# A change to a kernel

A Trainium2 kernel in raw Bass. Each change is traced through the code before it is run; then its result is given, and at the end why.

## The inputs

From the reference program:

~~~python
kernel_name = 'mk_metaformer_d1_conv_nchw1024_d4a4d3'
~~~

The reference program's inputs, by name, type and shape:

~~~text
x: float32 [1, 1024, 64, 64]
L0_conv_log_A: float32 [64]
L0_conv_dt_w: float32 [1, 64]
L0_conv_dt_b: float32 [1]
L0_conv_ln_w: float32 [64, 64]
L0_conv_ln_b: float32 [64, 64]
L0_ffn_in_proj_w: float32 [4096, 1024]
L0_ffn_conv1d_w: float32 [2048, 1, 4]
L0_ffn_conv1d_bias: float32 [2048]
L0_ffn_x_proj_w: float32 [96, 2048]
L0_ffn_dt_proj_w: float32 [2048, 64]
L0_ffn_dt_proj_bias: float32 [2048]
L0_ffn_A_log: float32 [2048, 16]
L0_ffn_D: float32 [2048]
L0_ffn_conv1d_b_w: float32 [2048, 1, 4]
L0_ffn_conv1d_b_bias: float32 [2048]
L0_ffn_x_proj_b_w: float32 [96, 2048]
L0_ffn_dt_proj_b_w: float32 [2048, 64]
L0_ffn_dt_proj_b_bias: float32 [2048]
L0_ffn_A_b_log: float32 [2048, 16]
L0_ffn_D_b: float32 [2048]
L0_ffn_out_proj_w: float32 [1024, 2048]
~~~

## The kernel

This version passes the check below. Parts that the changes do not touch are left out, as marked.

~~~python
from contextlib import ExitStack
import concourse.bass as bass
from concourse import mybir
F32 = mybir.dt.float32
ALU = mybir.AluOpType
ACT = mybir.ActivationFunctionType
P = 128
C = 1024
HW = 4096
ROW = 64
NT = HW // P
KT = C // P
DI = 2048
DB = DI // P
NS = 16
R = 64
XO = R + 2 * NS
T = 512
NCH = HW // T
TB = T // P
TAPS = 4
HALO = TAPS - 1
G = 4
NG = NS // G
NOUT = 6
PN = [0, 3, 6, 9]
VN = [n for n in range(NS) if n not in PN]
NV, NP = len(VN), len(PN)
NW = 4
# ... lines 30 to 48 left out
    def sb(self, name, shape):
        return self.stack.enter_context(self.nc.sbuf_tensor(f"{self.stage}_{name}", shape, F32))
# ... lines 51 to 57 left out
def stage_channel_norm(nc, passed, xn, ident, mean_w, mean_ps, x_d):
    NX = 3
    FULL, LEFT = NT // NX, NT % NX
    with Scope(nc, "n1") as sc:
# ... lines 62 to 75 left out
        def _(pool):
            nc.gpsimd.memset(ident[:], 0.0).then_inc(const_ready, 1)
            pool.wait_ge(const_ready, 1)
            nc.gpsimd.affine_select(out=ident[:], in_=ident[:], compare_op=ALU.not_equal, fill=1.0, base=0,
# ... lines 80 to 95 left out
        def _(pe):
# ... lines 97 to 99 left out
            def transpose(j, i):
                pe.wait_ge(x_loaded[i], (j + 1) * LOAD)
                pe.wait_ge(normalised, j * NX + i + 1)
                for k in range(KT):
                    last = nc.tensor.matmul(xt[:, i, k * P:(k + 1) * P], xin[:, i, k], ident[:], is_transpose=True,
                                            start=(k % 4 == 0), stop=(k % 4 == 3))
                last.then_inc(transposed, 1)
# ... lines 107 to 122 left out
        def _(dve):
            def statistics(j, i):
                dve.wait_ge(transposed, j * NX + i + 1)
                for h in range(2):
                    last = nc.vector.bn_stats(stats[:, i, h], xt[:, i, h * 512:(h + 1) * 512])
                last.then_inc(chain, 1)
# ... lines 129 to 158 left out
def stage_pixel_variance(nc, xn, mean_w, mean_ps, rstd2):
    with Scope(nc, "n2") as sc:
# ... lines 161 to 189 left out
        def _(pe):
# ... lines 191 to 194 left out
            with pe.Fori(0, NT // 2) as j:
                for s in range(2):
                    pe.wait_ge(squared, j * 2 + s + 1)
                    for h in range(2):
                        last = nc.tensor.matmul(var_ps[:, h * 512:(h + 1) * 512], mean_w[:],
                                                sq[:, s, h * 512:(h + 1) * 512], start=False, stop=False)
                    last.then_inc(summed, 1)
            for h in range(2):
                last = nc.tensor.matmul(var_ps[:, h * 512:(h + 1) * 512], zero[:, 0:P], zero[:], start=False, stop=True)
            last.then_inc(var_done, 1)
def stage_channel_scan(nc, passed, xn, ident, rstd2, mv, x_d, lnw_d, lnb_d, dtw_d, dtb_d, loga_d):
    with Scope(nc, "n3") as sc:
# ... lines 207 to 219 left out
        sp_done, decay_done, scan_done = sc.sem("sp_done"), sc.sem("decay_done"), sc.sem("scan_done")
# ... lines 221 to 240 left out
        def _(dve):
# ... lines 242 to 266 left out
            def scan(j):
                for s in range(2):
                    dve.wait_ge(decay_done, j * 2 + s + 3)
                    dve.wait_ge(added, j * 2 + s + 1)
                    nc.vector.tensor_tensor_scan(scanned[:, s], decay[:, s], xn[:, ds(j * (2 * C) + s * C, C)], 0.0,
                                                 ALU.mult, ALU.add).then_inc(scan_done, 1)
                for s in range(2):
                    dve.wait_ge(scan_done, j * 2 + s + 3)
# ... lines 275 to 277 left out
                for s in range(2):
                    hold(dve, added, j * 2 + s + 3, passed)
                    for h in range(2):
                        last = nc.vector.bn_stats(stats[:, s, h], xn[:, ds(j * (2 * C) + s * C + h * 512, 512)])
                    last.then_inc(chain, 1)
# ... lines 283 to 302 left out
        def _(act):
# ... lines 304 to 309 left out
            act.sem_inc(scan_done, 2)
            with act.Fori(0, NT // 2) as j:
                for s in range(2):
                    act.wait_ge(relu_done, j * 2 + s + 1)
                    nc.scalar.activation(mag[:, s], dt_ps[:, s], ACT.Abs, bias=dtb[:]).then_inc(ab_done, 1)
# ... lines 315 to 317 left out
                for s in range(2):
                    act.wait_ge(ab_done, j * 4 + s + 3)
                    nc.scalar.activation(mag[:, s], mag[:, s], ACT.Ln, bias=1.0).then_inc(log_done, 1)
                for s in range(2):
                    act.wait_ge(par_loaded, 5 * LOAD)
                    act.wait_ge(sp_done, j * 2 + s + 1)
                    act.wait_ge(scan_done, j * 2 + s + 1)
# ... lines 325 to 327 left out
        def _(pe):
            def dt_rows(j, ahead):
                for s in range(2):
# ... lines 331 to 333 left out
                    for h in range(2):
                        last = nc.tensor.matmul(dt_ps[:, s, h * 512:(h + 1) * 512], row_w[:],
                                                xn[:, ds(j * (2 * C) + s * C + h * 512, 512)], start=True, stop=True)
                    last.then_inc(dt_done, 1)
            def transpose(j):
                for s in range(2):
                    pe.wait_ge(x_loaded[s], (j + 1) * LOAD)
                    pe.wait_ge(added, j * 2 + s + 1)
                    for k in range(KT):
                        last = nc.tensor.matmul(xt[:, s, k * P:(k + 1) * P], xin[:, s, k], ident[:], is_transpose=True,
                                                start=(k % 4 == 0), stop=(k % 4 == 3))
                    last.then_inc(transposed, 1)
# ... lines 346 to 351 left out
def stage_token_norm(nc, xn, ident, mv, hnT_d, x1T_d, x_pad_d):
    with Scope(nc, "n4") as sc:
# ... lines 354 to 356 left out
        zero = sc.sb("zero", [P, DB * NS])
# ... lines 358 to 390 left out
        def _(act):
# ... lines 392 to 394 left out
            with act.Fori(0, NT // 2) as j:
                for s in range(2):
                    act.wait_ge(stats_ready, 1)
                    act.wait_ge(hn_t, j * 2 + s + 1)
                    nc.scalar.activation(hn[:, s], xn[:, ds(j * (2 * C) + s * C, C)], ACT.Identity,
                                         bias=nmr[:, ds(j * 2 + s, 1)],
# ... lines 401 to 406 left out
        def _(pe):
            pe.sem_inc(hn_t, 2)
            pe.sem_inc(x_t, 2)
            with pe.Fori(0, NT // 2) as j:
                for s in range(2):
                    pe.wait_ge(x_moved, j * 2 + s + 1)
                    pe.wait_ge(x_copied, j * 2 + s + 1)
                    for k in range(KT):
                        last = nc.tensor.matmul(x_ps[:, s, k * P:(k + 1) * P], xs[:, s, k * P:(k + 1) * P], ident[:],
                                                is_transpose=True, start=(k % 4 == 0), stop=(k % 4 == 3))
                    last.then_inc(x_t, 1)
                    pe.wait_ge(normed, j * 2 + s + 1)
                    pe.wait_ge(hn_copied, j * 2 + s + 1)
                    for k in range(KT):
                        last = nc.tensor.matmul(hn_ps[:, s, k * P:(k + 1) * P], hn[:, s, k * P:(k + 1) * P], ident[:],
                                                is_transpose=True, start=(k % 4 == 0), stop=(k % 4 == 3))
                    last.then_inc(hn_t, 1)
        @block.sync
        def _(sp):
            for s in range(2):
                sp.sem_inc(hn_stored[s], LOAD)
                sp.sem_inc(x_stored[s], LOAD)
            sp.wait_ge(zero_ready, 1)
            for side in (0, HALO + HW):
                sp.dma_start(x_pad_d[:, side:side + HALO].rearrange("(b p) t -> p b t", p=P),
                             zero[:, 0:DB * HALO].rearrange("p (b t) -> p b t", t=HALO)).then_inc(zero_stored, LOAD)
            with sp.Fori(0, NT // 2) as j:
                for s in range(2):
                    sp.wait_ge(x_copied, j * 2 + s + 3)
                    sp.dma_start(x1_v[:, :, ds(j * (2 * P) + s * P, P)],
                                 x_out[:, s].rearrange("p (k t) -> p k t", t=P)).then_inc(x_stored[s], LOAD)
                    sp.wait_ge(hn_copied, j * 2 + s + 3)
                    sp.dma_start(hn_v[:, :, ds(j * (2 * P) + s * P, P)],
                                 hn_out[:, s].rearrange("p (k t) -> p k t", t=P)).then_inc(hn_stored[s], LOAD)
            sp.wait_ge(zero_stored, 2 * LOAD)
            for s in range(2):
                sp.wait_ge(x_stored[s], (NT // 2 + 1) * LOAD)
                sp.wait_ge(hn_stored[s], (NT // 2 + 1) * LOAD)
def stage_scan(nc, rev, ident, hnT_d, win_d, wx_d, wdt_d, convp_d, par_d, skip_d,
               x_pad_d, xc_d, z_d, bc_d, yT_d):
    name = "bwd" if rev else "fwd"
    first = rev
    with Scope(nc, name) as sc:
        hn = sc.sb("hn", [P, KT, T])
        win = sc.sb("win", [P, 2, KT, P])
        diag = sc.sb("diag", [P, 2, TAPS, P])
        wx = sc.sb("wx", [P, 2, XO])
        convp = sc.sb("convp", [P, 2, TAPS + 1])
        x = sc.sb("x", [P, 2, T + HALO])
        xc_out = sc.sb("xc_out", [P, 2, T])
        z_out = sc.sb("z_out", [P, 2, T])
        zero = sc.sb("zero", [P, T])
        proj = sc.sb("proj", [XO, T])
        bcast_b, bcast_c = sc.sb("bcast_b", [P, NS, T]), sc.sb("bcast_c", [P, NS, T])
        par, skip = sc.sb("par", [P, 2, 1 + NS]), sc.sb("skip", [P, 2, 1])
        wdt = sc.sb("wdt", [R, 2, P])
# ... lines 463 to 469 stand in the diff
        hc = sc.sb("hc", [P, NOUT, T])
        hs, hp = sc.sb("hs", [P, NP, T]), sc.sb("hp", [P, NP, T])
        y_out = sc.sb("y_out", [P, 2, TB, P])
        da = sc.ps("da", [P, 3, T])
        h = sc.ps("h", [P, 2, T])
        yT = sc.ps("yT", [P, TB, P])
        proj_ps = sc.ps("proj_ps", [P, T])
        misc = sc.ps("misc", [P, T])
        names = ("setup", "hn_loaded", "diag_done", "in_mm", "in_copied", "conv_mm", "xc_copied", "proj_mm",
                 "proj_closed", "proj_copied", "bc_stored", "dt_mm", "dt_read", "v_done", "abs_exp", "ln_done",
                 "aneg_step", "pre_step", "du_done", "ud_done", "exp_done", "w_done", "scan_done", "hc_done", "h_saved",
                 "hc_used", "hp_done", "hp_used", "yT_copied", "stored", "passed")
        S = {n: sc.sem(n) for n in names}
        b_loaded, c_loaded = [sc.sem(f"b_loaded{g}") for g in range(NG)], [sc.sem(f"c_loaded{g}") for g in range(NG)]
        a_in, p_in, b_in, win_in = ([sc.sem(f"{n}{s}") for s in range(2)] for n in ("a_in", "p_in", "b_in", "win_in"))
        NA = 3
        NPL = 3
        NB = 1
        SCR = 4 * NW - 3
        def t0(k):
            return (NCH - 1) * T - k * T if rev else k * T
        def col(k):
            return t0(k) + HALO
        def flip(ap):
            return ap[:, ::-1] if rev else ap
        last_col = 0 if rev else T - 1
        def h_slot(n):
            if n in PN:
                return hs[:, PN.index(n)]
            return h[:, VN.index(n) % 2]
        def state_at(j, s, end, n):
            if end and s == 1:
                return state[:, n:n + 1]
            return state[:, ds(j * (2 * NS) + (s + 1) * NS + n, 1)]
        def state_before(j, s, n):
            return state[:, ds(j * (2 * NS) + s * NS + n, 1)]
        x_at = 0 if rev else HALO
        tap_at = [HALO - k if rev else k for k in range(TAPS)]
        def chunks(eng, pair, between, prologue):
            prologue()
            with eng.Fori(0, DB // 2) as j:
                pair(eng, j, j, a=True, b=False)
            between()
            with eng.Fori(0, NCH - 1) as k:
                with eng.Fori(0, DB // 2 - 1) as j:
                    pair(eng, k * (DB // 2) + j, j, a=True, b=True, k=k)
                pair(eng, k * (DB // 2) + DB // 2 - 1, DB // 2 - 1, a=True, b=True, k=k, end=True)
            with eng.Fori(0, DB // 2 - 1) as j:
                pair(eng, (NCH - 1) * (DB // 2) + j, j, a=False, b=True, k=NCH - 1)
            pair(eng, NCH * (DB // 2) - 1, DB // 2 - 1, a=False, b=True, k=NCH - 1, end=True)
# ... lines 520 to 527 stand in the diff
        all_stores = base[False, True] + DB * stores[False, True]
        block = sc.block()
        @block.sync
        def _(sp):
            def load_win(s, db):
                sp.dma_start(win[:, s], win_d[ds(db, 1)].rearrange("o p k d -> (o p) k d")).then_inc(win_in[s], LOAD)
            def load_hn(k):
                sp.dma_start(hn[:], hnT_d.rearrange("(k p) t -> p k t", p=P)[:, :, ds(t0(k), T)]
                             ).then_inc(S["hn_loaded"], LOAD)
            def load_a(s, db, k, with_win=True):
                if first and with_win:
                    load_win(s, db)
                if first:
                    halo = x[:, s, T:T + HALO]
                    sp.dma_start(halo, x_pad_d[ds(db * P, P), ds(col(k) + T, HALO)]).then_inc(a_in[s], LOAD)
                else:
                    sp.dma_start(x[:, s], x_pad_d[ds(db * P, P), ds(t0(k), T + HALO)]).then_inc(a_in[s], LOAD)
                sp.dma_start(wx[:, s], wx_d[ds(db, 1)].rearrange("o p k -> (o p) k")).then_inc(a_in[s], LOAD)
                sp.dma_start(convp[:, s], convp_d[ds(db, 1)].rearrange("o p k -> (o p) k")).then_inc(a_in[s], LOAD)
            def load_p(s, u_, db):
                sp.dma_start(wdt[:, s], wdt_d[ds(db, 1)].rearrange("o p k -> (o p) k")).then_inc(p_in[s], LOAD)
                sp.dma_start(par[:, s], par_d[ds(db, 1)].rearrange("o p k -> (o p) k")).then_inc(p_in[s], LOAD)
                sp.dma_start(xc[:, s], xc_d[ds(u_, 1)].rearrange("o p k -> (o p) k")).then_inc(p_in[s], LOAD)
            def load_b(s, u_, db):
                sp.dma_start(skip[:, s], skip_d[ds(db, 1)].rearrange("o p k -> (o p) k")).then_inc(b_in[s], LOAD)
                if not first:
                    load_win(s, db)
            def broadcast(k, ub=None, hn_chunk=None):
                hold(sp, S["proj_copied"], k + 1, S["passed"])
                sp.dma_start(bc_d[ds(k, 1)].rearrange("o n t -> (o n) t"), proj[R:XO, :]).then_inc(S["bc_stored"], LOAD)
                hold(sp, S["bc_stored"], k * LOAD + LOAD, S["passed"])
                for c, g in ((0, 0), (0, 1), (1, 0), (0, 2), (1, 1), (0, 3), (1, 2), (1, 3)):
                    if hn_chunk is not None and (c, g) == (0, 2):
                        load_hn(hn_chunk)
                    if ub is not None and c == 0:
                        hold(sp, S["w_done"], ub * NS + g * G + G, S["passed"])
                    elif ub is not None:
                        in_v, in_p = (sum(n < (g + 1) * G for n in ns) for ns in (VN, PN))
                        hold(sp, S["hc_done"], ub * NV + in_v + 2, S["passed"])
                        hold(sp, S["hp_done"], ub * NP + in_p + NP, S["passed"])
                    dst, sem = ((bcast_b, b_loaded), (bcast_c, c_loaded))[c]
                    src = bc_d[ds(k, 1)][:, c * NS + g * G:c * NS + (g + 1) * G].rearrange("o n t -> (o n) t")
                    sp.dma_start(dst[:, g * G:(g + 1) * G], src.partition_broadcast(P)).then_inc(sem[g], LOAD)
            def pair(eng, m, j, a, b, k=None, end=False, more=True):
                n = stores[a, b]
                ma = a_pair(m, b)
                ka = 0 if not b else k + 1
                start = base[a, b] + (m * (2 * n) if b and a or not b else (m - (NCH - 1) * (DB // 2)) * (2 * n))
                for s in range(2):
                    if not b and first and not end:
                        hold(sp, S["in_mm"], ma * 2 + s + 1, S["passed"])
                        load_win(s, j * 2 + s + 2)
                for s in range(2):
                    db = j * 2 + s
                    ua, ub = ma * 2 + s, m * 2 + s
                    db2 = s if end else db + 2
                    nxt2 = b and (a or not end)
# ... lines 585 to 596 left out
                    if a and b and end and s == 0 and (more or not first):
# ... lines 598 to 603 left out
                    if a and b and end and s == 1:
# ... lines 605 to 613 left out
                    if b:
                        hold(sp, S["exp_done"], ub * NS + (2 * NS + 1), S["passed"])
                        hold(sp, S["ud_done"], ub + 3, S["passed"])
                    if nxt2 and a and (more or not end):
                        load_a(s, db2, ka + 1 if end else ka)
# ... lines 619 to 636 left out
            pair(sp, DB // 2 - 1, DB // 2 - 1, a=True, b=False, end=True)
            between()
            with sp.Fori(0, NCH - 2) as k:
                with sp.Fori(0, DB // 2 - 1) as j:
                    pair(sp, k * (DB // 2) + j, j, a=True, b=True, k=k)
                pair(sp, k * (DB // 2) + DB // 2 - 1, DB // 2 - 1, a=True, b=True, k=k, end=True)
            for k, a in ((NCH - 2, True), (NCH - 1, False)):
                with sp.Fori(0, DB // 2 - 1) as j:
                    pair(sp, k * (DB // 2) + j, j, a=a, b=True, k=k)
                pair(sp, (k + 1) * (DB // 2) - 1, DB // 2 - 1, a=a, b=True, k=k, end=True, more=False)
# ... lines 647 to 650 left out
        def _(pe):
            def dt_matmul(s, loads):
                pe.wait_ge(p_in[s], loads)
                nc.tensor.matmul(misc[:], wdt[:, s], proj[0:R, :], start=True, stop=True).then_inc(S["dt_mm"], 1)
            def in_proj(s, ma, m, chunk_loads, i0, i1, bank=misc[:]):
# ... lines 656 to 658 left out
                for i in range(i0, i1):
                    last = nc.tensor.matmul(bank, win[:, s, i], hn[:, i], start=(i == 0), stop=(i == KT - 1))
                if i1 == KT:
                    last.then_inc(S["in_mm"], 1)
            def convolution(s, ma, bank=misc[:]):
# ... lines 664 to 668 left out
                for i in range(TAPS):
                    last = nc.tensor.matmul(bank, diag[:, s, i], x[:, s, tap_at[i]:tap_at[i] + T], start=(i == 0),
                                            stop=(i == TAPS - 1))
                last.then_inc(S["conv_mm"], 1)
# ... lines 673 to 680 left out
                                 stop=True).then_inc(S["proj_closed"], 1)
            def pair(eng, m, j, a, b, k=None, end=False):
                ma = a_pair(m, b)
                if not b:
                    for s in range(2):
                        if first:
                            pe.wait_ge(S["in_copied"], ma * 2 + s + 1)
                            in_proj(s, ma, m, LOAD, 0, KT, bank=h[:, s])
                    for s in range(2):
                        pe.wait_ge(S["xc_copied"], ma * 2 + s + 1)
                        convolution(s, ma, bank=da[:, s])
                    for s in range(2):
                        projection(s, ma)
                    return
                for s in range(2):
                    ua, ub = ma * 2 + s, m * 2 + s
                    nxt = a or not (end and s == 1)
                    late = a and end and s == 1
                    hn_loads = (k + 2 if first else k + 1) * LOAD
                    with_in = a or not first
                    own_in = with_in and not (end and s == 1)
                    ahead_in = with_in and end and s == 0
                    for n in range(NS):
                        if nxt and n == (LATE if late else 0):
                            pe.wait_ge(S["dt_read"], ub + 1)
                            if late:
                                pe.wait_ge(S["proj_copied"], k + 2)
                                pe.wait_ge(S["xc_copied"], ua + 3)
                            elif a:
                                pe.wait_ge(S["xc_copied"], ua + 2)
                            elif not first:
                                pe.wait_ge(S["in_copied"], ub + 2)
                            dt_matmul(1 - s, (m + s) * (NPL * LOAD) + NPL * LOAD)
                            if late:
                                open_projection()
                        if own_in and IN <= n < IN + 4:
                            if n == IN:
                                pe.wait_ge(S["dt_read"], ub + 2)
                            in_proj(s, ma, m, hn_loads, 2 * (n - IN), 2 * (n - IN) + 2)
                        if ahead_in and IN2 <= n < IN2 + 4:
                            if n == IN2:
                                pe.wait_ge(S["in_copied"], (ua if first else ub) + 3)
                            in_proj(1, ma, m, hn_loads, 2 * (n - IN2), 2 * (n - IN2) + 2)
                        if a and n == (0 if late else 13 if end else CONV):
                            pe.wait_ge(S["in_copied"], (ua if first else ub) + (4 if end and s == 0 else 3))
                            if late:
                                pe.wait_ge(S["xc_copied"], ua + 2)
                            convolution(s, ma)
                        if a and not end and n == PROJ:
                            projection(s, ma)
                        if late and n == 4:
# ... lines 732 to 742 stand in the diff
                            if i == 0:
                                pe.wait_ge(S["yT_copied"], ub + 1)
# ... lines 745 to 760 stand in the diff
                dt_matmul(0, NPL * LOAD)
                open_projection()
            def prologue():
                pe.sem_inc(S["hc_used"], NOUT)
                pe.sem_inc(S["hp_used"], NP)
                pe.sem_inc(S["conv_mm"], 2)
                pe.wait_ge(S["setup"], 3)
                open_projection()
            chunks(pe, pair, between, prologue)
            close_projection()
        @block.scalar
# ... lines 772 to 778 stand in the diff
                    nc.scalar.activation(mag[:], v[:], ACT.Abs, bias=par[:, s, 0:1]).then_inc(S["abs_exp"], 1)
                    nc.scalar.activation(v[:], v[:], ACT.Relu, bias=par[:, s, 0:1]).then_inc(S["abs_exp"], 1)
                elif step == 1:
                    nc.scalar.activation(aneg[:, s], par[:, s, 1:1 + NS], ACT.Exp).then_inc(S["aneg_step"], 1)
                    act.wait_ge(S["abs_exp"], b_p1 * 3 - 1)
                    nc.scalar.activation(mag[:], mag[:], ACT.Exp, scale=-1.0).then_inc(S["abs_exp"], 1)
                    act.wait_ge(S["aneg_step"], b_p1 * 2 - 1)
                    nc.scalar.mul(aneg[:, s], aneg[:, s], -1.0).then_inc(S["aneg_step"], 1)
                elif step == 2:
                    act.wait_ge(S["abs_exp"], b_p1 * 3)
                    nc.scalar.activation(mag[:], mag[:], ACT.Ln, bias=1.0).then_inc(S["ln_done"], 1)
            def in_copy(s, ma, m, bank=misc[:]):
                act.wait_ge(S["in_mm"], (ma if first else m) * 2 + s + 1)
                if first:
                    act.wait_ge(a_in[s], (ma + 1) * (NA * LOAD))
                    out = x[:, s, x_at:x_at + T]
                else:
                    act.wait_ge(b_in[s], (m + 1) * (NB * LOAD))
                    out = z_out[:, s]
                nc.scalar.activation(out, bank, ACT.Copy).then_inc(S["in_copied"], 1)
            def xc_copy(s, ma, bank=misc[:]):
                act.wait_ge(a_in[s], (ma + 1) * (NA * LOAD))
                act.wait_ge(S["conv_mm"], ma * 2 + s + 3)
                nc.scalar.activation(xc_out[:, s], bank, ACT.Identity,
                                     bias=convp[:, s, TAPS:TAPS + 1]).then_inc(S["xc_copied"], 1)
            def proj_copy(chunk):
# ... lines 805 to 811 stand in the diff
                act.wait_ge(S["conv_mm"], ma * 2 + s + 1)
                for i in range(TAPS):
                    nc.scalar.activation(diag[:, s, i], ident[:], ACT.Copy,
                                         scale=convp[:, s, i:i + 1]).then_inc(S["diag_done"], 1)
            def save(j, s, end, n):
                if n < 3:
                    nc.scalar.activation(state_before(j, s, NS - 3 + n), h_slot(NS - 3 + n)[:, last_col:last_col + 1],
                                         ACT.Copy).then_inc(S["h_saved"], 1)
                else:
                    nc.scalar.activation(state_at(j, s, end, n - 3), h_slot(n - 3)[:, last_col:last_col + 1],
                                         ACT.Copy).then_inc(S["h_saved"], 1)
            def pair(eng, m, j, a, b, k=None, end=False):
                ma = a_pair(m, b)
                if not b:
                    for s in range(2):
                        diagonal(s, ma)
                        if first:
                            in_copy(s, ma, m, h[:, s])
                    for s in range(2):
                        xc_copy(s, ma, da[:, s])
                    return
                for s in range(2):
                    nxt = a or not (end and s == 1)
                    late = a and end and s == 1
# ... lines 836 to 843 stand in the diff
                            act.wait_ge(b_in[s], (m + 1) * (NB * LOAD))
                        nc.scalar.activation(da[:, (s * NS + n) % 3], delta[:, s], ACT.Exp,
                                             scale=aneg[:, s, n:n + 1]).then_inc(S["exp_done"], 1)
                        if n == 3:
                            yT_copy(1 - s, m * 2 + s)
                        if n == 10:
                            nc.scalar.activation(ud[:, s], u[:, s], ACT.Copy,
                                                 scale=skip[:, s]).then_inc(S["ud_done"], 1)
                        if nxt and n == read_at:
                            act.wait_ge(p_in[1 - s], (m + s) * (NPL * LOAD) + NPL * LOAD)
                            dt_read(1 - s, m * 2 + s + 2)
                        if nxt and n in ln_steps:
                            softplus_tail(1 - s, m * 2 + s + 2, ln_steps.index(n))
                        if a and n == 5 and not late:
                            diagonal(s, ma)
                        if a and end and s == 0 and n == 12:
                            diagonal(1, ma)
                        if with_in and not (end and s == 1) and n == 9:
                            in_copy(s, ma, m)
                        if with_in and end and s == 0 and n == 14:
                            in_copy(1, ma, m)
                        if a and not end and n == 14:
                            xc_copy(s, ma)
                        if late and n == 2:
                            xc_copy(0, ma)
                        if late and n == 5:
                            xc_copy(1, ma)
                        if late and n == 7:
                            proj_copy(k + 1)
            def between():
                proj_copy(0)
                act.wait_ge(p_in[0], NPL * LOAD)
                act.wait_ge(S["setup"], 4)
                dt_read(0, 1)
                for step in range(3):
                    softplus_tail(0, 1, step)
            def prologue():
                act.sem_inc(S["in_copied"], 2)
                act.sem_inc(S["xc_copied"], 2)
                act.sem_inc(S["exp_done"], NS + 1)
                act.sem_inc(S["ud_done"], 2)
                act.wait_ge(S["setup"], 3)
            chunks(act, pair, between, prologue)
            act.wait_ge(S["stored"], all_stores * LOAD)
            yT_copy(1, NCH * DB)
        @block.gpsimd
# ... lines 890 to 896 stand in the diff
                nc.gpsimd.tensor_scalar(u[:, s], xc[:, s], 10.0, -10.0, ALU.min, ALU.max).then_inc(S["pre_step"], 1)
                pool.wait_ge(S["ln_done"], b + 1)
                pool.wait_ge(S["abs_exp"], b * 3 + 3)
                pool.wait_ge(S["exp_done"], b * NS + 1)
                nc.gpsimd.tensor_tensor(delta[:, s], v[:], mag[:], ALU.add).then_inc(S["pre_step"], 1)
                pool.wait_ge(S["pre_step"], b * 2 + 2)
                nc.gpsimd.tensor_tensor(du[:, s], delta[:, s], u[:, s], ALU.mult).then_inc(S["du_done"], 1)
            def weigh_b(s, b, g, chunk, single=False):
                pool.wait_ge(S["du_done"], b + 1)
                pool.wait_ge(b_loaded[g], chunk * LOAD + LOAD)
                pool.wait_ge(S["scan_done"], b * NS + (g * G + G - NW * G + SCR))
                if single:
                    for i in range(G):
                        nc.gpsimd.tensor_tensor(w[:, g, i], du[:, s], bcast_b[:, g * G + i],
                                                ALU.mult).then_inc(S["w_done"], 1)
                else:
                    nc.gpsimd.tensor_tensor(w[:, g], du[:, s].unsqueeze(1).to_broadcast([P, G, T]),
                                            bcast_b[:, g * G:(g + 1) * G], ALU.mult).then_inc(S["w_done"], G)
            def weigh_c(b, i, chunk):
                n = PN[i]
                pool.wait_ge(c_loaded[n // G], chunk * LOAD + LOAD)
                pool.wait_ge(S["scan_done"], b * NS + (n + 1 + SCR))
                pool.wait_ge(S["hp_used"], b * NP + i + 1)
                nc.gpsimd.tensor_tensor(hp[:, i], hs[:, i], bcast_c[:, n], ALU.mult).then_inc(S["hp_done"], 1)
            def pair(eng, m, j, a, b, k=None, end=False):
                if not b:
                    return
                for s in range(2):
                    ub = m * 2 + s
                    nxt = a or not (end and s == 1)
                    late = a and end and s == 1
                    k2 = k + 1 if late else k
                    p_loads = (m + s) * (NPL * LOAD) + NPL * LOAD
                    weigh_b(s, ub, 2, k)
                    if nxt and not late:
                        clip_v(ub + 1)
                    weigh_c(ub, 0, k)
                    weigh_b(s, ub, 3, k)
                    weigh_c(ub, 1, k)
                    weigh_c(ub, 2, k)
                    if late:
                        clip_v(ub + 1)
                        weigh_c(ub, 3, k)
                    if nxt:
                        scan_input(1 - s, ub + 1, p_loads)
                        weigh_b(1 - s, ub + 1, 0, k2, single=late)
                    if not late:
                        weigh_c(ub, 3, k)
                    if nxt:
                        weigh_b(1 - s, ub + 1, 1, k2)
            def between():
                clip_v(0)
                scan_input(0, 0, NPL * LOAD)
                weigh_b(0, 0, 0, 0, single=True)
                weigh_b(0, 0, 1, 0)
            def prologue():
                pool.sem_inc(S["hp_done"], NP)
                nc.gpsimd.memset(zero[:], 0.0).then_inc(S["setup"], 1)
                nc.gpsimd.memset(state[:], 0.0).then_inc(S["setup"], 1)
            chunks(pool, pair, between, prologue)
        @block.vector
        def _(dve):
            def slot_free(b, n):
                if n in PN:
                    dve.wait_ge(S["hp_done"], b * NP + (PN.index(n) + 1))
                else:
                    dve.wait_ge(S["hc_done"], b * NV + VN.index(n) + 1)
            def pair(eng, m, j, a, b, k=None, end=False):
                ma = a_pair(m, b)
                for s in range(2):
                    if not b:
                        continue
                    def scan(n):
                        p = s * NS + n
                        dve.wait_ge(S["exp_done"], m * 32 + (p + 1 + NS + 1))
                        if n < G or n % G == 0:
                            dve.wait_ge(S["w_done"], m * 32 + (s * 16 + (n + 1 if n < G else n + G)))
                        slot_free(m * 2 + s, n)
                        nc.vector.tensor_tensor_scan(flip(h_slot(n)), flip(da[:, p % 3]),
                                                     flip(w[:, n // G, n % G]),
                                                     state_at(j, s, end, n), ALU.mult,
                                                     ALU.add).then_inc(S["scan_done"], 1)
                    def weigh(n):
                        p, i = s * NS + n, s * NV + VN.index(n)
                        dve.wait_ge(c_loaded[n // G], k * LOAD + LOAD)
                        dve.wait_ge(S["scan_done"], m * 32 + p + 1 + SCR)
                        dve.wait_ge(S["hc_used"], m * (2 * NV) + i + 1)
                        if a or not end or s == 0 or n < NS - 3:
                            dve.wait_ge(S["h_saved"], m * (2 * NS) + (s * NS + n + 4))
                        nc.vector.tensor_tensor(hc[:, i % NOUT], h_slot(n), bcast_c[:, n],
# ... lines 987 to 995 stand in the diff
                nc.vector.memset(h[:], 0.0).then_inc(S["setup"], 1)
            def prologue():
                dve.sem_inc(S["scan_done"], SCR)
                dve.sem_inc(S["hc_done"], 2)
                nc.vector.memset(yT[:], 0.0).then_inc(S["setup"], 1)
            chunks(dve, pair, between, prologue)
def stage_out(nc, passed, ident, yf_d, yb_d, z_d, wout_d, x1T_d, out_d):
    with Scope(nc, "out") as sc:
        wout = sc.sb("wout", [P, KT, DB, P])
        yg = sc.sb("yg", [P, 2, DB, T])
        yf, yb = sc.sb("yf", [P, 2, T]), sc.sb("yb", [P, 2, T])
        z, sz = sc.sb("z", [P, 2, T]), sc.sb("sz", [P, 2, T])
        x1 = sc.sb("x1", [P, 2, T])
        o, test = sc.sb("o", [P, 2, T]), sc.sb("test", [P, 2, T])
        zero, one, minus = sc.sb("zero", [P, T]), sc.sb("one", [P, T]), sc.sb("minus", [P, T])
        yt_ps, o_ps = sc.ps("yt_ps", [P, 2, T]), sc.ps("o_ps", [P, 2, T])
        w_loaded, const_ready = sc.sem("w_loaded"), sc.sem("const_ready")
        y_loaded, x_loaded = [sc.sem(f"y_loaded{s}") for s in range(2)], [sc.sem(f"x_loaded{s}") for s in range(2)]
        o_stored = [sc.sem(f"o_stored{s}") for s in range(2)]
        summed, silu_done, yt_done, gated = sc.sem("summed"), sc.sem("silu_done"), sc.sem("yt_done"), sc.sem("gated")
        o_mm, o_read, o_step, o_done = sc.sem("o_mm"), sc.sem("o_read"), sc.sem("o_step"), sc.sem("o_done")
        STEPS = 6
        block = sc.block()
        def chunks(eng, prepare, project, ahead=0):
            def step(c, g, q):
                q2 = q + ahead
                if q2 < KT:
                    prepare(c + 1, 1 - g, q2)
                elif not (isinstance(c, int) and c + 2 == NCH):
                    prepare(c + 2, g, q2 - KT)
                project(c, g, q)
            for q in range(KT):
                prepare(0, 0, q)
            for q in range(ahead):
                prepare(1, 1, q)
            with eng.Fori(0, NCH // 2 - 1) as i:
                for g in range(2):
                    for q in range(KT):
                        step(i * 2 + g, g, q)
            for q in range(KT):
                step(NCH - 2, 0, q)
            for q in range(KT):
                project(NCH - 1, 1, q)
        @block.sync
        def _(sp):
            sp.sem_inc(o_stored[0], LOAD)
            sp.sem_inc(o_stored[1], LOAD)
            def prepare(c, g, q):
                for s in range(2):
                    db = 2 * q + s
                    hold(sp, gated, c * DB + db + 1, passed)
# ... lines 1047 to 1080 left out
        def _(pe):
            def prepare(c, g, q):
                for s in range(2):
# ... lines 1084 to 1086 left out
                    for tb in range(TB):
                        last = nc.tensor.matmul(yt_ps[:, s, tb * P:(tb + 1) * P], yf[:, s, tb * P:(tb + 1) * P],
                                                ident[:], is_transpose=True, start=(tb == 0), stop=(tb == TB - 1))
                    last.then_inc(yt_done, 1)
            def project(c, g, q):
# ... lines 1092 to 1095 left out
                for b in range(DB):
                    last = nc.tensor.matmul(o_ps[:, q % 2], wout[:, q, b], yg[:, g, b], start=(b == 0),
                                            stop=(b == DB - 1))
                last.then_inc(o_mm, 1)
# ... lines 1100 to 1133 left out
def metaformer(nc, x, dt_w, dt_b, log_a, ln_w, ln_b, winx, winz, wout, wx, wdt, convp, par, skip, out):
# ... lines 1135 to 1139 left out
    bc = scratch("bc", (NCH, 2 * NS, T))
    yT = [scratch(f"yT{d}", (NCH * DB + 1, P, TB, P)) for d in range(2)]
    with Scope(nc, "all") as top:
        ident = top.sb("ident", [P, P])
        passed = top.sem("passed")
        with Scope(nc, "norm") as sc:
# ... lines 1146 to 1149 left out
            with Scope(nc, "mean") as ms:
                mean_ps = ms.ps("mean_ps", [P, C])
                stage_channel_norm(nc, passed, xn, ident, mean_w, mean_ps, x)
                stage_pixel_variance(nc, xn, mean_w, mean_ps, rstd2)
            stage_channel_scan(nc, passed, xn, ident, rstd2, mv, x, ln_w, ln_b, dt_w, dt_b, log_a)
            stage_token_norm(nc, xn, ident, mv, hnT, x1T, x_pad)
        for rev in (True, False):
            d = int(rev)
            stage_scan(nc, rev, ident, hnT, winx if rev else winz, wx[d], wdt[d], convp[d], par[d], skip[d], x_pad, xc, z, bc,
                       yT[d])
        stage_out(nc, passed, ident, yT[0], yT[1], z, wout, x1T, out)
def kernel(**inputs):
# ... lines 1162 to 1181 left out
    for d, b in enumerate(("", "b_")):
        arrays[f"wx{d}"] = g[f"L0_ffn_x_proj_{b}w"].T.reshape(DB, P, XO)
        arrays[f"wdt{d}"] = g[f"L0_ffn_dt_proj_{b}w"].reshape(DB, P, R).transpose(0, 2, 1)
        arrays[f"convp{d}"] = per_block(g[f"L0_ffn_conv1d_{b}w"], g[f"L0_ffn_conv1d_{b}bias"])
        arrays[f"par{d}"] = per_block(g[f"L0_ffn_dt_proj_{b}bias"], g["L0_ffn_A_b_log" if d else "L0_ffn_A_log"])
# ... lines 1187 to 1191 left out
    both = {n: [ap[f"{n}0"], ap[f"{n}1"]] for n in ("wx", "wdt", "convp", "par", "skip")}
    metaformer(nc, ap["x"], ap["dt_w"], ap["dt_b"], ap["log_a"], ap["ln_w"], ap["ln_b"], ap["winx"], ap["winz"],
               ap["wout"], both["wx"], both["wdt"], both["convp"], both["par"], both["skip"], out)
    r = run_bass_kernel_spmd(nc, [arrays], core_ids=[0])
    return r.results[0]["out"].reshape(1, C, 64, 64)
~~~

## The check

Each version is built for the chip and then run in the instruction-level simulator with its race detector on. The run must end, and the outputs must be finite and agree with the reference within bounds. A version can fail by a data race, a semaphore race, a deadlock, NaN or inf, wrong values, a read of memory that it has not written, or a refusal by the build. The simulator fills memory that was never written with NaN and refuses most reads of bytes that still belong to an earlier tile.

## Change 1, to the kernel above

~~~diff
--- before.py
+++ after.py
@@ -463,7 +463,7 @@
         xc = sc.sb("xc", [P, 2, T])
         state = sc.sb("state", [P, DB * NS])
         aneg = sc.sb("aneg", [P, 2, NS])
-        v = sc.sb("v", [P, T])
+        v, dt = sc.sb("v", [P, T]), sc.sb("dt", [P, T])
         mag = sc.sb("mag", [P, T])
         delta, u, du, ud = (sc.sb(n, [P, 2, T]) for n in ("delta", "u", "du", "ud"))
         w = sc.sb("w", [P, NW, G, T])
@@ -520,8 +520,8 @@
         def a_pair(m, b):
             return m + DB // 2 if b else m
         LATE = 5
-        IN, IN2, CONV, PROJ = 2, 7, 9, 15
-        POOL_AT = [5, 9, 10, 15]
+        IN, IN2, CONV, PROJ, SKIP = 2, 7, 8, 13, 12
+        POOL_AT = [5, 9, 10, 14]
         stores = {(True, False): (2 if first else 1), (True, True): 3, (False, True): (1 if first else 2)}
         base = {(True, False): 0, (True, True): DB * stores[True, False],
                 (False, True): DB * stores[True, False] + DB * (NCH - 1) * stores[True, True]}
@@ -732,11 +732,19 @@
                             projection(0, ma)
                             projection(1, ma)
                             close_projection()
-                        if n == NS - 1:
+                        if n == SKIP:
                             pe.wait_ge(S["ud_done"], ub + 3)
                             for tb in range(TB):
                                 nc.tensor.matmul(yT[:, tb], ud[:, s, tb * P:(tb + 1) * P], ident[:],
                                                  is_transpose=True, start=False, stop=False)
+                        if n in POOL_AT:
+                            i = POOL_AT.index(n)
+                            pe.wait_ge(S["hp_done"], m * (2 * NP) + s * NP + i + 1 + NP)
+                            for tb in range(TB):
+                                last = nc.tensor.matmul(yT[:, tb], hp[:, i, tb * P:(tb + 1) * P], ident[:],
+                                                        is_transpose=True, start=False,
+                                                        stop=False)
+                            last.then_inc(S["hp_used"], 1)
                         if n in VN:
                             i = VN.index(n)
                             pe.wait_ge(S["hc_done"], m * (2 * NV) + s * NV + i + 3)
@@ -745,16 +753,8 @@
                             for tb in range(TB):
                                 last = nc.tensor.matmul(yT[:, tb], hc[:, (s * NV + i) % NOUT, tb * P:(tb + 1) * P],
                                                         ident[:], is_transpose=True, start=(i == 0 and tb == 0),
-                                                        stop=False)
+                                                        stop=(i == NV - 1 and tb == TB - 1))
                             last.then_inc(S["hc_used"], 1)
-                        if n in POOL_AT:
-                            i = POOL_AT.index(n)
-                            pe.wait_ge(S["hp_done"], m * (2 * NP) + s * NP + i + 1 + NP)
-                            for tb in range(TB):
-                                last = nc.tensor.matmul(yT[:, tb], hp[:, i, tb * P:(tb + 1) * P], ident[:],
-                                                        is_transpose=True, start=False,
-                                                        stop=(i == NP - 1 and tb == TB - 1))
-                            last.then_inc(S["hp_used"], 1)
             def between():
                 close_projection()
                 pe.wait_ge(S["proj_copied"], 1)
@@ -772,7 +772,7 @@
         def _(act):
             def dt_read(s, b_p1):
                 act.wait_ge(S["dt_mm"], b_p1)
-                nc.scalar.activation(v[:], misc[:], ACT.Identity, bias=par[:, s, 0:1]).then_inc(S["dt_read"], 1)
+                nc.scalar.activation(dt[:], misc[:], ACT.Identity, bias=par[:, s, 0:1]).then_inc(S["dt_read"], 1)
             def softplus_tail(s, b_p1, step):
                 if step == 0:
                     act.wait_ge(S["v_done"], b_p1)
@@ -805,7 +805,7 @@
                 act.wait_ge(S["proj_closed"], chunk + 1)
                 nc.scalar.activation(proj[:], proj_ps[0:XO, :], ACT.Copy).then_inc(S["proj_copied"], 1)
             def yT_copy(s, b):
-                act.wait_ge(S["hp_used"], b * NP + NP)
+                act.wait_ge(S["hc_used"], b * NV + NOUT)
                 nc.scalar.activation(y_out[:, s], yT[:], ACT.Copy).then_inc(S["yT_copied"], 1)
             def diagonal(s, ma):
                 act.wait_ge(a_in[s], (ma + 1) * (NA * LOAD))
@@ -836,8 +836,13 @@
                     with_in = a or not first
                     read_at, ln_steps = (9, (11, 12, 13)) if late else (4, (6, 7, 8))
                     for n in range(NS):
-                        act.wait_ge(S["scan_done"], m * 32 + (s * 16 + n - (1 if s == 0 and n < 2 else 2) + SCR))
-                        save(j, s, end, n)
+                        act.wait_ge(S["scan_done"], m * 32 + (s * 16 + n - 2 + SCR))
+                        if s or n != 2:
+                            save(j, s, end, n)
+                        if s == 0 and n < 2:
+                            act.wait_ge(S["scan_done"], m * 32 + (n - 1 + SCR))
+                        if s == 0 and n == 1:
+                            save(j, s, end, 2)
                         if n == 0:
                             act.wait_ge(S["pre_step"], m * 4 + s * 2 + 2)
                             act.wait_ge(S["aneg_step"], m * 4 + s * 2 + 2)
@@ -890,7 +895,7 @@
         def _(pool):
             def clip_v(b):
                 hold(pool, S["dt_read"], b + 1, S["passed"])
-                nc.gpsimd.tensor_scalar(v[:], v[:], 1e-5, 1.0, ALU.max, ALU.min).then_inc(S["v_done"], 1)
+                nc.gpsimd.tensor_scalar(v[:], dt[:], 1e-5, 1.0, ALU.max, ALU.min).then_inc(S["v_done"], 1)
             def scan_input(s, b, p_loads):
                 pool.wait_ge(p_in[s], p_loads)
                 hold(pool, S["ud_done"], b + 1, S["passed"])
@@ -987,9 +992,9 @@
                                                 ALU.mult).then_inc(S["hc_done"], 1)
                     for n in range(NS):
                         scan(n)
-                        if n - 1 in VN:
-                            weigh(n - 1)
-                    weigh(NS - 1)
+                        if n in VN and VN.index(n) % 2:
+                            weigh(VN[VN.index(n) - 1])
+                            weigh(n)
             def between():
                 dve.wait_ge(S["setup"], 3)
                 dve.wait_ge(S["proj_copied"], 1)
~~~

### Trace

1. The hunks, in the diff's order.
 - SBUF: new `dt` [128,512] fp32 beside `v`.
 - Constants: `CONV` 9→8, `PROJ` 15→13, new `SKIP` = 12, last `POOL_AT` 15→14.
 - PE: the ud transpose moves from n=15 to n=12; the hp transposes move in front of the hc ones; `stop` moves from the last hp to the last hc (bank `yT`; `hp_used`, `hc_used`).
 - ACT: `dt_read` writes `dt`, not `v`.
 - ACT: `yT_copy` waits `hc_used`, not `hp_used`.
 - ACT: saves precede the stricter scan wait at s=0; `save(...,2)` moves from trip 2 to trip 1 there.
 - Pool: `clip_v` reads `dt` and writes `v`.
 - DVE: weighing is done in pairs after the odd-indexed V scan (`h`, `hc`, `h_saved`).

2. Space. In KiB, approximately: hn 16, win 8, diag 4, wx/convp/par/skip/aneg 1.1, x 4.02, xc_out 4, z_out 4, zero 2, proj 2, bcast 64, wdt 1, xc 4, state 1, v 2, mag 2, delta/u/du/ud 16, w 32, hc 12, hs+hp 16, y_out 4, ident 0.5. That is about 199.6, and 201.6 with `dt`. The Trainium skill's SBUF page gives about 208 usable, so more than 6 KiB remain. PSUM is unchanged at 3+2+1+1+1 = 8 banks.

3. Who writes `dt` before `clip_v` reads it? `dt_read(0, 1)` writes it whole, then increments `dt_read`; `clip_v(0)` holds on `dt_read` 1. Can a later `dt_read` overwrite it too early? ACT's softplus step 0 has `act.wait_ge(S["v_done"], b_p1)`, which follows the clip, and it precedes the next `dt_read` on ACT. Closed.

4. Can `clip_v(ub+1)` overwrite `v` while block ub's value is in use? Users are ACT's Abs and Relu, and Pool's delta add. The clip holds on `dt_read` ub+2, issued in ACT's block ub at trip 4 (9 when late). Before that, trip 0 waited `pre_step` m*4+s*2+2, which is the delta add of ub, and that add had waited `abs_exp`. All users are therefore complete by semaphore. The operands are fp32 SBUF, legal for Pool.

5. DVE order. VN = 1,2,4,5,7,8,10,11,12,13,14,15; odd indices fall at n = 2,5,8,11,13,15. The sequence is scan 0,1,2, weigh 1,2, scan 3,4,5, weigh 4,5, and so on to weigh 14,15: twelve weighs, indices still ascending, so `hc_done` and the hc slots keep their meaning. Does a scan overwrite an unweighed h bank? scan(4) takes h[0] and waits `hc_done` b*12+3; minus the initial 2 that is b*12+1, the weigh of 1. scan(1) of a new block needs b*12-1 real, the weigh of 14. Two banks suffice.

6. Does a weigh straight after its own scan deadlock on ACT? weigh(2) waits `h_saved` for state 2, taken at ACT trip 5. With SCR removed, trips 3, 4 and 5 require 1, 2 and 3 scans; scan 2 supplies the third. Generally trip n+3 needs n+1 scans, never scan n+1. weigh(5), (8) and (11) use trips 8, 11 and 14, needing 6, 9 and 12 scans.

7. Other ACT waits on the way to those trips.
 - Trip 3: `yT_copy` needs only the previous block's PE work.
 - Trip 4: `dt_read` needs the dt matmul at PE n=0.
 - Trips 6–8: `v_done` needs Pool's clip, which follows weigh_b group 2 and needs no further scan of this block.
 - Trip 9: `in_copy` needs PE n=2..5, hence weigh(4), available after scan 5 and trip 7's save.
 - Late block: trip 2 needs the previous block's convolution, trip 5 the one at PE n=0, trip 7 `proj_copy` needs PE n=4, whose earlier hc work is weigh(1) and weigh(2); weigh(2) needs trip 5's save, which precedes that trip's `xc_copy(1)`. Trip 9 needs PE n=5, hence weigh(4), released by trip 7's save. Trip 11 needs `clip_v`, which follows hp products up to state 6.
 None reaches a scan that DVE is holding.

8. Block boundary, the delicate part. weigh(13) now precedes scan(14), so it needs the next block's save 0. For s=0, ACT first waits m*32-2 real (scan 13), saves state 13, then waits m*32-1 before exp 0. The old order would have demanded scan 14 first; the new one breaks that cycle. Trip 1 waits m*32-1, saves 14, waits m*32, saves 15, then runs exp 1. weigh(14) and weigh(15) need counts 18 and 19 of the finished block: saves 1 and 2 of trip 1. For s=1 trips 0,1,2 wait 14,15,16 scans of the pair and save 13,14,15. In the last block the condition skips n≥13.

9. Is a da bank overwritten early? At s=0, p=0 uses slot 0, last read by p=30; the second wait m*32-1 covers it. p=1 uses slot 1, read by p=31; m*32 covers it. Slot 2 was read by p=29. In the middle, exp n waits n-2 scans, covering scan n-3. Closed.

10. Bank collisions on h. The PSUM page makes even two reads by different engines in one bank and quadrant an error. Each save follows its scan's semaphore, and weigh(n) waits that save. Saving state 15 from h[1] waits scan 15; weigh(13), the other h[1] reader, ran before scan 14. At m=0 the saves read h after its zeroing (`setup` 4), and scans 1 and 2 wait exps issued after the saves. Ordered throughout.

11. `yT` group. Start is at n=1, tb 0; hp at 5, 9, 10, 14, ud at 12, the last hc at 15 with `stop`. Nothing precedes the start within a block, since n=0 touches no yT. `yT_copy` for b waits b*12+6, that is b*12 real, all previous hc transposes; the tensor page states that matmuls complete in program order, so ud and hp are included. The next block's first hc waits `yT_copied` ub+1, so `hc_used` cannot run ahead. The final copy needs NCH*DB*12+6, exactly reached.

12. Earlier PE reads. At n=12 ud waits `ud_done` ub+3, minus 2 is ub+1, written at ACT trip 10. At n=14 hp index 3 waits Pool's product of state 9, which follows next-block `scan_input` (softplus at trips 6–8) and group 0 weighing (scan 3), or precedes them when late. Neither waits on PE n=14. Pool reuses hp by `hp_used`, still incremented per index.

13. `CONV` 8: PE waits `in_copied`, ACT trip 9, which needs scan 6 and in_proj ending at n=5. `PROJ` 13: the printed part of `projection` lacks its wait. Its input, xc_copy at trip 14, needs 12 scans and the convolution at n=8. With PE parked at n=13, DVE's weigh(13) (index 9) needs only hc index 3 transposed, long done. `misc` keeps its alternation of `dt_read`, `in_copied` and `xc_copied` waits.

14. SP holds on `hc_done` and `hp_done` for the next broadcast. weigh(14) still completes through the next block's trip 1 as before, and weigh(15) moved from trip 2 to trip 1, so these holds gain no later dependency. The hidden SP lines are unchanged by the diff.

15. Weighing. No fault was found. The riskiest new access is weigh(13) ahead of scan(14), a possible cycle with ACT's next block; `act.wait_ge(S["scan_done"], m * 32 + (s * 16 + n - 2 + SCR))` followed at once by the save closes it, and the later m*32-1 wait protects da. The forecast is a pass, with some doubt left for the hidden SP and projection lines.

Verdict before the run: it passes the check (chance of passing: 90 in 100).

### Result

The version passed the check.

## Why change 1 passed

A near version deadlocked:

~~~text
DeadlockException: Deadlock detected!
simulate(): machine quiescent with 14 timeline(s) still parked — deadlock:
  Core 0: ACT waits for DVE, DVE waits for ACT.
  The program has branches, so an instruction said to be still to come may never run.
  Core 0: ACT is stuck at I-18511 (FusedRegOps, just before kernel.py:818): bwd_scan_done (Sem123) is 43 and must be >= 44. DVE I-5825 (TensorScalarPtr, kernel.py:975) adds 1 on each pass of its loop, and DVE is stuck in that loop at I-6417; 127 more instructions would add to it.
[cut]
~~~

From that version to this one:

~~~diff
--- before.py
+++ after.py
@@ -837,6 +837,11 @@
                     read_at, ln_steps = (9, (11, 12, 13)) if late else (4, (6, 7, 8))
                     for n in range(NS):
-                        act.wait_ge(S["scan_done"], m * 32 + (s * 16 + n - (1 if s == 0 and n < 2 else 2) + SCR))
-                        save(j, s, end, n)
+                        act.wait_ge(S["scan_done"], m * 32 + (s * 16 + n - 2 + SCR))
+                        if s or n != 2:
+                            save(j, s, end, n)
+                        if s == 0 and n < 2:
+                            act.wait_ge(S["scan_done"], m * 32 + (n - 1 + SCR))
+                        if s == 0 and n == 1:
+                            save(j, s, end, 2)
                         if n == 0:
                             act.wait_ge(S["pre_step"], m * 4 + s * 2 + 2)
~~~

The tightest place is the end of a two-block pair. The new DVE order runs `weigh(n)` right after the odd-indexed `scan(n)`, so for s=1 `weigh(13)` precedes `scan(14)`. That weigh waits `h_saved` at m*32 + 33, the first save of ACT's next pair.

The near version keeps the old ACT wait there. With SCR = 13, at s=0, n=0 it is m*32 + 12, or 44 at m=1: 31 real scans, so `scan(14)` must be done before state 13 is saved. The message shows exactly this: `bwd_scan_done` "is 43 and must be >= 44". Thirty scans are done, the last being `scan(13)`. DVE is likely parked in `weigh(13)`; the message does not name its wait.

The passing version waits `n - 2 + SCR`, which is 43 at m=1, so the save runs and DVE goes on. The stricter wait, `m * 32 + (n - 1 + SCR)`, now follows the save and still protects `da`: slot 0 was last read by the 31st scan, slot 1 by the 32nd.

In the kernel before the change the same ACT wait was safe, because `weigh(n - 1)` ran after `scan(n)`: `scan(14)` came before `weigh(13)`. The rule comes from the code: a save that a weigh needs must not wait for a scan queued behind that weigh.

On a chip. No chip run of this version is shown, and a pass in the simulator leaves that open.

The trace in hindsight. The forecast was right. Step 8 decided it: it names the cycle through `weigh(13)`, next-pair save 0 and `scan(14)`, and counts the relaxed wait as m*32-2 real scans; the near run's 43 against 44 is that cycle at m=1. Step 9 gives the other half, the `da` reuse at 31 and 32 scans. Step 13 rested partly on left-out lines: the wait in `projection`, and the opening waits of `in_proj` and `convolution`. Step 14 rested partly on the hidden SP lines. The pass settles those doubts for the checker.

To carry over. When a consumer is moved ahead of later producers on one in-order queue, recount every wait of the other engine that must release it, especially at the block boundary. If that wait also guards buffer reuse, check that the release comes before the stricter count and the reuse after it.
